# A change to a kernel

A Trainium2 kernel in Tile. Each change is traced through the code before it is run; then its result is given, and at the end why.

## The inputs

From the reference program:

~~~python
kernel_name = 'mk_conv_attn_hybrid_d2_conv_nchw128_c3f0bf'
~~~

The reference program's inputs, by name, type and shape:

~~~text
x: float32 [4, 128, 64, 64]
L0_conv_Wq: float32 [2, 4, 32, 128]
L0_conv_Wk: float32 [2, 4, 32, 128]
L0_conv_Wv: float32 [2, 4, 32, 128]
L0_conv_Wo: float32 [2, 4, 128, 32]
L0_conv_cpe_w: float32 [128, 1, 3, 3]
L0_conv_cpe_b: float32 [128]
L0_conv_ln_g: float32 [1, 128, 1, 1]
L0_conv_ln_b: float32 [1, 128, 1, 1]
L1_attn_W: float32 [384, 128]
L1_attn_b: float32 [384]
L1_ffn_W: float32 [128, 128]
L1_ffn_V: float32 [128, 128]
L1_ffn_gamma: float32 [128]
L1_ffn_beta: float32 [128]
~~~

## The kernel

This version passes the check below. Parts that the changes do not touch are left out, as marked.

~~~python
import math
from contextlib import ExitStack
import concourse.bass as bass
import concourse.tile as tile
from concourse import mybir
from concourse.masks import make_identity
from concourse._compat import with_exitstack
F32 = mybir.dt.float32
BF16 = mybir.dt.bfloat16
AF = mybir.ActivationFunctionType
ALU = mybir.AluOpType
AX = mybir.AxisListType
PSUM = bass.MemoryType.PSUM
P = 128
B, H, W = 4, 64, 64
T = H * W
WS = 16
NB = H // WS
WT = WS * WS
BR, HEADS, HD = 2, 4, 32
KR = 2
BLOCKS = ((0, 6, 0), (6, 10, 4), (10, 16, 8))
BAND = WS * W
NCH = BAND // P
BIG = 1.0e30
LAM = 0.5
SEGS = 128
SEG = T // SEGS
NH = 2 * NB
HSEGS = SEGS // NH
WARM = 11
TOL = 5e-7
TINY, HUGE = 1e-30, 1e30
QROWS = 4
NQT = WS // QROWS
QT = QROWS * WS
QKEY0 = (0, 2, 6, 8)
@with_exitstack
def conv_attn_hybrid(ctx: ExitStack, tc: tile.TileContext, ins: dict, out: bass.AP):
    nc = tc.nc
    fast = ExitStack()
    const = fast.enter_context(tc.tile_pool(name="const", bufs=1))
    dram = fast.enter_context(tc.tile_pool(name="dram", bufs=1, space=bass.MemoryType.DRAM))
    dram4 = fast.enter_context(tc.tile_pool(name="dram4", bufs=4, space=bass.MemoryType.DRAM))
    resd = [dram.tile([P, 2 * NB, BAND // 2], F32, name=f"resd{b}") for b in range(B)]
    def loaded(name, shape, dt=F32, src=None, eng=None):
        t = const.tile(shape, dt, name=name)
        (eng or nc.sync).dma_start(t, ins[name] if src is None else src)
        return t
    ident = const.tile([P, P], F32, name="ident")
    make_identity(nc, ident)
    ones = const.tile([P, P], F32, name="ones")
    nc.vector.memset(ones, 1.0)
    zeros = const.tile([P, P], BF16, name="zeros")
    nc.vector.memset(zeros, 0.0)
    causal = const.tile([P, P], F32, name="causal")
# ... lines 57 to 66 left out
    mhalf = const.tile([P, NCH], F32, name="mhalf")
    nc.vector.memset(mhalf, -0.5)
    ln_g = loaded("ln_g", [P, 1], eng=nc.scalar)
    ln_b = loaded("ln_b", [P, 1], eng=nc.scalar)
    cpe_w = loaded("cpe_w", [P, 9], eng=nc.scalar)
    cpe_b = loaded("cpe_b", [P, 1], eng=nc.scalar)
    wqT = loaded("wqT", [P, BR * P], eng=nc.scalar)
    wkT = loaded("wkT", [P, BR * P], eng=nc.scalar)
    wvT = loaded("wvT", [P, BR * P], eng=nc.scalar)
    mask_k = loaded("mask_k", [P, P], BF16, eng=nc.scalar)
    mask_q = loaded("mask_q", [P, BR * WT], BF16, eng=nc.scalar)
    pad_c = loaded("pad_c", [P, 16], eng=nc.scalar)
    woT = loaded("woT", [P, BR, P], eng=nc.scalar)
    awT = loaded("awT", [P, 3 * P], eng=nc.scalar)
    ab = loaded("ab", [P, 3], eng=nc.scalar)
    abv = loaded("abv", [P, P], src=ins["abv"].partition_broadcast(P), eng=nc.scalar)
    fwT = loaded("fwT", [P, P], eng=nc.scalar)
    fvT = loaded("fvT", [P, P], eng=nc.scalar)
    gamma = loaded("gamma", [P, 1], eng=nc.scalar)
    beta = loaded("beta", [P, 1], eng=nc.scalar)
    nc.vector.tensor_scalar(cpe_w[:, 4:5], cpe_w[:, 4:5], 1.0, None, ALU.add)
    rect = math.sqrt(1.0 + LAM * LAM * (BR - 1))
    nc.vector.tensor_scalar(woT[:, 0], woT[:, 0], 1.0 / rect, None, ALU.mult)
    nc.vector.tensor_scalar(woT[:, 1], woT[:, 1], LAM / rect, None, ALU.mult)
    ab1 = const.tile([P, 2], F32, name="ab1")
    nc.vector.tensor_scalar(ab1, ab[:, :2], 1.0, None, ALU.add)
    dmax = const.tile([P, 16], F32, name="dmax")
    nc.vector.memset(dmax, 1.0)
    dmin = const.tile([P, 16], F32, name="dmin")
    nc.vector.memset(dmin, 1.0)
    v1s = []
    for i in range(2):
        t = const.tile([P, 4, P + 1], F32, name=f"v1_{i}")
        nc.vector.memset(t, 1.0)
        v1s.append(t)
    stats = const.tile([P, B * T // 512, 6], F32, name="stats")
    wx = const.tile([P, B, NH, SEG, HSEGS], F32, name="wx")
    main = ExitStack()
    p1 = main.enter_context(tc.tile_pool(name="p1", bufs=1))
    p2 = main.enter_context(tc.tile_pool(name="p2", bufs=2))
    p3 = main.enter_context(tc.tile_pool(name="p3", bufs=3))
    px = main.enter_context(tc.tile_pool(name="px", bufs=3))
    p6 = main.enter_context(tc.tile_pool(name="p6", bufs=6))
    ps = main.enter_context(tc.tile_pool(name="ps", bufs=8, space=PSUM))
    class InOrder:
        def __init__(self, engine):
            self.engine = engine
        def __getattr__(self, name):
            op = getattr(self.engine, name)
            return lambda *a, **k: tc.keep_in_program_order(op(*a, **k))
    pe, dve, act, pool = map(InOrder, (nc.tensor, nc.vector, nc.scalar, nc.gpsimd))
    def bank():
        return ps.tile([P, 512], F32, tag="bank", name="bank")
    def run(g):
        for _ in g:
            pass
    bands = [(b, wi) for b in range(B) for wi in range(NB)]
    scale = HD ** -0.5
    def measured(pieces, eps):
        n = len(pieces)
        st = p3.tile([P, 4, 6], F32, tag="st", name="st")
        mv = p3.tile([P, 4, 2], F32, tag="mv", name="mv")
        for j, piece in enumerate(pieces):
            dve.bn_stats(st[:, j, :], piece)
        for j in range(n):
            dve.bn_aggr(mv[:, j, :], st[:, j, :])
        rs = p3.tile([P, 4], F32, tag="rs", name="rs")
        pool.tensor_scalar(rs[:, :n], mv[:, :n, 1], eps, 1.0, ALU.add, ALU.mult)
        pool.tensor_tensor(rs[:, :n], rs[:, :n], mhalf[:, :n], ALU.pow)
        return pieces, mv, rs
    def normed(found, tiles, tag):
        pieces, mv, rs = found
        xn = tiles.tile([P, 4, P], F32, tag=tag, name=tag)
        for j, piece in enumerate(pieces):
            dve.tensor_scalar(
                xn[:, j, :], piece, mv[:, j, 0:1], rs[:, j : j + 1], ALU.subtract, ALU.mult
            )
        return xn
    def turned(xn, j0, n):
        tps = bank()
        for j in range(n):
            pe.transpose(tps[:, j * P : (j + 1) * P], xn[:, j0 + j, :], ident)
        return tps
    xin = {}
    ypads = {}
    y2s = {}
    heads = {}
    def load_head(n):
        b, wi = bands[n]
        heads[n] = p1.tile([P, P], F32, tag="head", name="head")
        nc.sync.dma_start(heads[n], ins["xt"][b, wi, :, 0, :])
    def load(n):
        b, wi = bands[n]
        xin[n] = p3.tile([P, NCH, P], F32, tag="xin", name="xin")
        nc.sync.dma_start(xin[n], ins["xt"][b, wi])
    def padded(n):
        if n not in ypads:
            ypads[n] = p2.tile([P, WS + 2, W + 2], F32, tag="ypad", name="ypad")
        return ypads[n]
    def norm_rows(n):
        b, wi = bands[n]
        y = padded(n)
        below = wi < NB - 1
        first, end = (0 if wi == 0 else 1), NCH + below
        def evict(dst, src):
            act.activation(dst, src, AF.Identity, bias=ln_b, scale=ln_g)
        groups = [(0, 4), (4, 8), (8, 9)] if wi == 0 else [(1, 5), (5, end)]
        found = None
        for g in range(len(groups) + 1):
            if g:
                j0, j1 = groups[g - 1]
                xn = normed(found, p2, "xf")
            if g < len(groups):
                found = measured(
                    [xin[n][:, j, :] if j < NCH else heads.pop(n + 1) for j in range(*groups[g])],
                    1e-6,
                )
            if g:
                rows = turned(xn, 0, j1 - j0)[:, : (j1 - j0) * P]
                rows = rows.rearrange("p (r w) -> p r w", w=W)
                k1 = min(2 * j1 + 1, WS + 2)
                evict(y[:, 2 * j0 + 1 : k1, 1 : W + 1], rows[:, : k1 - 2 * j0 - 1, :])
                if j1 > NCH:
                    evict(padded(n + 1)[:, 1:3, 1 : W + 1], rows[:, 2 * (NCH - j0) :, :])
            yield
        ks = slice(1, WS + 1 + below)
        pool.tensor_copy(y[:, ks, 0:1], y[:, ks, 1:2])
        pool.tensor_copy(y[:, ks, W + 1 :], y[:, ks, W : W + 1])
        if wi == 0:
            pool.tensor_copy(y[:, 0, :], y[:, 1, :])
        if below:
            pool.tensor_copy(padded(n + 1)[:, 0, :], y[:, WS, :])
        else:
            pool.tensor_copy(y[:, WS + 1, :], y[:, WS, :])
    def taps(y2, y, c0, width):
        for tap in range(9):
            dy, dx = divmod(tap, 3)
            src = y[:, dy : dy + WS, c0 + dx : c0 + dx + width]
            if tap == 0:
                act.activation(y2, src, AF.Identity, bias=cpe_b, scale=cpe_w[:, 0:1])
            else:
                dve.scalar_tensor_tensor(
                    y2, src, cpe_w[:, tap : tap + 1], y2, ALU.mult, ALU.add
                )
            if tap % 8:
                yield
    def convolve_first():
        y = ypads.pop(0)
        for half in range(2):
            y2w = p2.tile([P, 2, WT], F32, tag="y2w", name="y2w")
            for k in range(2):
                y2 = y2w[:, k, :].rearrange("p (r c) -> p r c", c=WS)
                run(taps(y2, y, (2 * half + k) * WS, WS))
            y2s[0, half] = y2w
    def convolve(n, half):
        y = ypads[n] if half == 0 else ypads.pop(n)
        y2 = p2.tile([P, WS, 2 * WS], F32, tag="y2", name="y2")
        yield from taps(y2, y, half * 2 * WS, 2 * WS)
        y2w = p2.tile([P, 2, WT], F32, tag="y2w", name="y2w")
        act.copy(
            y2w.rearrange("p n (r c) -> p n r c", c=WS),
            y2.rearrange("p r (n c) -> p n r c", c=WS),
        )
        y2s[n, half] = y2w
    def window_inputs(w, n, wj):
        y2 = y2s[n, wj // 2][:, wj % 2, :]
        for name, wT in (("q", wqT), ("k", wkT)):
            pps = bank()
            for br in range(BR):
                pe.matmul(
                    pps[:, br * WT : (br + 1) * WT],
                    wT[:, br * P : (br + 1) * P],
                    y2,
                    start=True,
                    stop=True,
                )
            w[name] = p2.tile([P, BR * WT], F32, tag=name, name=name)
            act.copy(w[name], pps)
            yield
        vps = bank()
        v_sb = p2.tile([P, 3, BR * P], F32, tag="v_sb", name="v_sb")
        for e in range(2):
            pe.matmul(
                vps[:, e * 256 : (e + 1) * 256],
                y2[:, e * P : (e + 1) * P],
                wvT,
                start=True,
                stop=True,
            )
        act.copy(v_sb[:, 0::2, :], vps.rearrange("p (e t) -> p e t", e=2))
        nc.sync.dma_start(v_sb[:64, 1, :], v_sb[64:, 0, :])
        nc.sync.dma_start(v_sb[64:, 1, :], v_sb[:64, 2, :])
        w["v"] = v_sb
        yield
    pieces = [(br, n) for br in range(BR) for n in range(len(BLOCKS))]
    def spans(br, n):
        r0, r1, key0 = BLOCKS[n]
        return slice(br * WT + r0 * WS, br * WT + r1 * WS), br * WT + key0 * WS
    def logits(w):
        sps = [bank() for _ in range(HEADS)]
        for h in range(HEADS):
            rows = slice(h * HD, (h + 1) * HD)
            pe.matmul(sps[h], mask_k[rows], mask_q[rows], start=True, stop=False)
        for br, n in pieces:
            cols, k0 = spans(br, n)
            for h in range(HEADS):
                rows = slice(h * HD, (h + 1) * HD)
                pe.matmul(
                    sps[h][:, cols],
                    w["k"][rows, k0 : k0 + P],
                    w["q"][rows, cols],
                    start=False,
                    stop=(br, n) == pieces[-1],
                )
        for h in range(HEADS):
            es = p2.tile([P, BR * WT], F32, tag=f"es{h}", name=f"es{h}")
            act.activation(es, sps[h], AF.Exp, scale=scale)
            w["es", h] = es
    def weighted(w):
        ops, dps = bank(), bank()
        for h in range(HEADS):
            rows = slice(h * HD, (h + 1) * HD)
            pe.matmul(dps[rows], ones[:, :HD], w["es", h], start=True, stop=True)
        den = p1.tile([P, BR * WT], F32, tag="den", name="den")
        act.copy(den, dps)
        dc = p2.tile([P, 16], F32, tag="dc", name="dc")
        nc.sync.dma_start(dc, den[::HD, :])
        yield
        for br, n in pieces:
            cols, _ = spans(br, n)
            for h in range(HEADS):
                rows = slice(h * HD, (h + 1) * HD)
                c0 = br * P + h * HD
                pe.matmul(
                    ops[rows, cols],
                    w["v"][:, n, c0 : c0 + HD],
                    w["es", h][:, cols],
                    start=(br, n) == pieces[0],
                    stop=(br, n) == pieces[-1],
                )
        o_sb = p1.tile([P, BR * WT], F32, tag="o_sb", name="o_sb")
        act.copy(o_sb, ops)
        dve.tensor_tensor(dc, dc, pad_c, ALU.add)
        rc = p2.tile([P, 16], F32, tag="rc", name="rc")
        dve.reciprocal(rc, dc)
        dve.tensor_tensor(dmax, dmax, dc, ALU.max)
        dve.tensor_tensor(dmin, dmin, dc, ALU.min)
        rd = dram4.tile([HEADS, BR * WT], F32, tag="rd", name="rd")
        nc.sync.dma_start(rd.rearrange("h (a e) -> (h a) e", e=16), rc)
        rden = p1.tile([P, BR * WT], F32, tag="rden", name="rden")
        nc.sync.dma_start(rden, rd.unsqueeze(1).to_broadcast([HEADS, HD, BR * WT]))
        w["o"], w["rden"] = o_sb, rden
        yield
    oTs = {}
    def scaled(n, wj, w):
        if wj == 0:
            oTs[n] = p1.tile([P, BR, WS, W], F32, tag="oT", name="oT")
        pool.tensor_tensor(
            oTs[n][:, :, :, wj * WS : (wj + 1) * WS],
            w["o"].rearrange("p (a r c) -> p a r c", a=BR, c=WS),
            w["rden"].rearrange("p (a r c) -> p a r c", a=BR, c=WS),
            ALU.mult,
        )
    states = {}
    class Half:
        def __init__(self, n, s):
            self.n, self.s = n, s
            self.b, self.hb = bands[n][0], 2 * bands[n][1] + s
    def output0(h):
        oT = oTs[h.n].rearrange("p a r c -> p a (r c)")
        h.x = px.tile([P, 4, P], F32, tag="x1", name="x1")
        yps = bank()
        for j in range(4):
            t = slice((4 * h.s + j) * P, (4 * h.s + j + 1) * P)
            for br in range(BR):
# ... lines 342 to 347 left out
                )
        dve.tensor_tensor(
            h.x,
            yps.rearrange("p (j c) -> p j c", c=P),
# ... lines 352 to 354 left out
        if h.s == 1:
            del oTs[h.n], xin[h.n]
    def measure(h):
        h.found = measured([h.x[:, j, :] for j in range(4)], 1e-5)
    def norm(h):
        h.xn = normed(h.found, p3, "xn")
    def turn(h):
        h.xl = p2.tile([P, 512], F32, tag="xl", name="xl")
        act.copy(h.xl, turned(h.xn, 0, 4))
    def feature(h, m):
        zps = bank()
        pe.matmul(zps, awT[:, m * P : (m + 1) * P], h.xl, start=True, stop=True)
        low = p2.tile([P, 512], F32, tag="low", name="low")
        act.activation(low, zps, AF.Exp, bias=ab[:, m : m + 1])
        f = p2.tile([P, 512], F32, tag=f"f{m}", name=f"f{m}")
        dve.tensor_scalar(low, low, 1.0, None, ALU.min)
        dve.scalar_tensor_tensor(f, zps, ab1[:, m : m + 1], low, ALU.add, ALU.max)
        return f
    def queries(h):
        h.qT = feature(h, 0)
    def keys(h):
        h.kT = feature(h, 1)
    def values(h):
# ... lines 378 to 386 left out
        h.v1 = v1s[h.s]
        dve.tensor_tensor(
            h.v1[:, :, :P],
            vvps.rearrange("p (j d) -> p j d", d=P),
# ... lines 391 to 393 left out
    def turn_keys(h):
        tps = bank()
        for j in range(4):
            pe.transpose(tps[:, j * P : (j + 1) * P], h.kT[:, j * P : (j + 1) * P], ident)
        h.k1 = p2.tile([P, 512], F32, tag="k1", name="k1")
        act.copy(h.k1, tps)
    def scores(h):
        aps = bank()
        for j in range(4):
            c = slice(j * P, (j + 1) * P)
            pe.matmul(aps[:, c], h.kT[:, c], h.qT[:, c], start=True, stop=True)
        h.aT = p2.tile([P, 4, P], F32, tag="aT", name="aT")
        dve.tensor_tensor(
            h.aT,
            aps.rearrange("p (j d) -> p j d", d=P),
            causal.unsqueeze(1).to_broadcast([P, 4, P]),
            ALU.mult,
        )
    def accumulate(h):
        h.states = [states.get(h.b)]
        for e in range(2):
# ... lines 415 to 421 left out
            for d in ds:
                new = p6.tile([P, P + 1], F32, tag="state", name="state")
                if h.states[-1] is None:
                    dve.tensor_copy(new, d)
                else:
                    dve.tensor_tensor(new, h.states[-1], d, ALU.add)
                h.states.append(new)
        states[h.b] = h.states.pop()
    def attend(h, e):
        nps = bank()
# ... lines 432 to 444 left out
        rd = p3.tile([P, 2, 1], F32, tag="rd", name="rd")
        dve.tensor_scalar(rd, nv[:, :, P:], 1e-6, None, ALU.add)
        dve.reciprocal(rd, rd)
        for i in range(2):
            x = h.x[:, 2 * e + i, :]
            dve.scalar_tensor_tensor(x, nv[:, i, :P], rd[:, i, :], x, ALU.mult, ALU.add)
    def keep(h):
        rs = p1.tile([P, SEG, HSEGS], F32, tag="rs_o", name="rs_o")
        act.copy(rs, turned(h.x, 0, 4).rearrange("p (k s) -> p s k", s=SEG))
        nc.sync.dma_start(resd[h.b][:, h.hb], rs.rearrange("p s k -> p (s k)"))
    def turn_last(h):
        h.xl = p2.tile([P, 512], F32, tag="xl2", name="xl2")
        act.copy(h.xl, turned(h.xn, 0, 4))
    def product(h):
        wps = bank()
        pe.matmul(wps, fwT, h.xl, start=True, stop=True)
        act.copy(wx[:, h.b, h.hb], wps.rearrange("p (k s) -> p s k", s=SEG))
        dve.bn_stats(
            stats[:, h.b * NH + h.hb, :], wx[:, h.b, h.hb].rearrange("p s k -> p (s k)")
        )
    def layer1(n, last):
        a, c = Half(n, 0), Half(n, 1)
        y, z = last
        order = [
            (keep, z), (norm, z), None,
            (product, y), None,
            (output0, a), (measure, a), None,
            (turn_last, z), None,
            (output0, c), (norm, a), (measure, c), None,
            (turn, a), None,
            (product, z), (norm, c), None,
            (queries, a), None,
            (keys, a), None,
            (turn, c), None,
            (values, a), None,
            (queries, c), None,
            (scores, a), None,
            (keys, c), None,
            (turn_keys, a), None,
            (values, c), None,
            (accumulate, a), None,
            (turn_keys, c), None,
            (attend, a, 0), None,
            (attend, a, 1), (measure, a), None,
            (scores, c), (keep, a), (norm, a), None,
            (accumulate, c), None,
            (turn_last, a), (attend, c, 0), None,
            (attend, c, 1), (measure, c), None,
        ]
        for what in order:
            if what is None:
                yield
            elif what[1] is not None:
                what[0](*what[1:])
        halves[n] = a, c
    halves = {}
    def layer1_end(y, z):
        norm(z)
        product(y)
        yield
        keep(z)
        turn_last(z)
        yield
        product(z)
    places = [(n, wj) for n in range(len(bands)) for wj in range(NB)]
    def front(n):
        yield from norm_rows(n)
        if bands[n][1]:
            yield
        for half in range(2):
            yield from convolve(n, half)
            yield
    load(0)
    load_head(1)
    load(1)
    run(norm_rows(0))
    convolve_first()
    windows = {0: {}}
    run(window_inputs(windows[0], 0, 0))
    ahead, behind = iter(()), iter(())
    steps = {4, 7, 8, 9, *range(11, 24), 0, 1, 2}
    def between(i, gap):
        nonlocal ahead
        next(behind, None)
        if i < len(places):
            n, wj = places[i]
            if 6 * wj + gap in steps:
                next(ahead, None)
            if (wj, gap) == (0, 2):
                run(ahead)
                ahead = front(n + 1) if n + 1 < len(bands) else iter(())
    for i in range(len(places) + 2):
        if i < len(places):
            n, wj = places[i]
            if wj == 0 and n + 1 < len(bands) and bands[n + 1][1] < NB - 1:
                load_head(n + 2)
            logits(windows[i])
        if 2 <= i:
            m, wjm = places[i - 2]
            scaled(m, wjm, windows.pop(i - 2))
            if wjm == NB - 1:
                run(behind)
                behind = layer1(m, halves.pop(m - 1, (None, None)))
        between(i, 0)
        if i < len(places) and wj == 1 and n + 2 < len(bands):
            load(n + 2)
        sums = weighted(windows[i - 1]) if 1 <= i <= len(places) else iter(())
        for gap in (1, 2):
            next(sums, None)
            between(i, gap)
        run(sums)
        inputs = iter(())
        if i + 1 < len(places):
            windows[i + 1] = {}
            inputs = window_inputs(windows[i + 1], *places[i + 1])
        for gap in (3, 4, 5):
            next(inputs, None)
            between(i, gap)
        run(inputs)
    run(behind)
    run(layer1_end(*halves.pop(len(bands) - 1)))
    main.close()
    sp = fast.enter_context(tc.tile_pool(name="sp", bufs=1))
    rec = ExitStack()
    ring = rec.enter_context(tc.tile_pool(name="ring", bufs=3))
    ps_r = rec.enter_context(tc.tile_pool(name="ps_r", bufs=3, space=PSUM))
    ps_m = rec.enter_context(tc.tile_pool(name="ps_m2", bufs=2, space=PSUM))
    res = sp.tile([P, B, NH, SEG, HSEGS], F32, name="res")
# ... lines 573 to 576 left out
    mv = sp.tile([P, 2], F32, name="mv")
    nc.vector.bn_aggr(mv, stats.rearrange("p n s -> p (n s)"))
    sc = sp.tile([P, 1], F32, name="sc")
    nc.gpsimd.tensor_scalar(sc, mv[:, 1:2], 1e-5, 1.0, ALU.add, ALU.mult)
    nc.gpsimd.tensor_tensor(sc, sc, mhalf[:, :1], ALU.pow)
    nc.vector.tensor_tensor(sc, sc, gamma, ALU.mult)
    shift = sp.tile([P, 1], F32, name="shift")
    nc.vector.tensor_tensor(shift, mv[:, 0:1], sc, ALU.mult)
    nc.vector.tensor_tensor(shift, beta, shift, ALU.subtract)
    NG = 2
    GB = B // NG
    GC = GB * SEGS
    def seeded(g, s):
        bk = ps_r.tile([P, 512], F32, tag=f"bank{g}", name=f"bank{g}")
        nc.vector.tensor_scalar(
            bk[:, :GC].rearrange("p (b n k) -> p b n k", n=NH, k=HSEGS),
            wx[:, g * GB : (g + 1) * GB, :, s, :],
            sc,
            shift,
            ALU.mult,
            ALU.add,
        )
        return bk[:, :GC]
    idle = sp.tile([P, 1], F32, name="idle")
    nc.scalar.activation(idle, ones[:, :1], AF.Sigmoid)
    for g in range(NG):
        for _ in range(3):
            bk = ps_r.tile([P, 512], F32, tag=f"bank{g}", name=f"bank{g}")
# ... lines 605 to 607 left out
    warm = [sp.tile([P, GB, SEGS + 1], F32, name=f"warm{g}") for g in range(NG)]
    spare = [sp.tile([P, GB, SEGS + 1], F32, name=f"spare{g}") for g in range(NG)]
    for g in range(NG):
        nc.gpsimd.memset(warm[g][:, :, 0:1], 0.0)
    for s in range(SEG - WARM, SEG):
        for g in range(NG):
            z = seeded(g, s)
            now, was = (warm[g], spare[g]) if (SEG - 1 - s) % 2 == 0 else (spare[g], warm[g])
            if s > SEG - WARM:
                nc.tensor.matmul(
# ... lines 618 to 623 left out
    for s in range(SEG):
        ys = ring.tile([P, B * SEGS], F32, tag="ys", name="ys")
# ... lines 626 to 631 left out
        ot = ring.tile([P, B, NH, HSEGS], F32, tag="ot", name="ot")
# ... lines 633 to 636 left out
    okc = sp.tile([P, NG + 1], F32, name="okc")
    for g in range(NG):
        d = sp.tile([P, GB, SEGS], F32, tag="d", name="d", bufs=2)
# ... lines 640 to 648 left out
    okp = ps_m.tile([P, 512], F32, tag="bank", name="bank")
    nc.tensor.matmul(okp[:1, : NG + 1], ones[:, :1], okc, start=True, stop=True)
    oks = sp.tile([1, 1], F32, name="oks")
    nc.vector.tensor_reduce(oks, okp[:1, : NG + 1], AX.X, ALU.add)
    bad = sp.tile([1, 1], mybir.dt.int32, name="bad")
# ... lines 654 to 660 left out
def general(ctx: ExitStack, tc: tile.TileContext, ins: dict, out: bass.AP):
    nc = tc.nc
    const = ctx.enter_context(tc.tile_pool(name="gconst", bufs=1))
    ident = const.tile([P, P], F32, name="ident")
    make_identity(nc, ident)
    ident16 = const.tile([P, P], BF16, name="ident16")
    nc.vector.tensor_copy(ident16, ident)
    ones = const.tile([P, P], F32, name="ones")
    nc.vector.memset(ones, 1.0)
    mean_col = const.tile([P, 1], F32, name="mean_col")
    nc.vector.memset(mean_col, 1.0 / P)
    center = const.tile([P, P], F32, name="center")
    nc.vector.tensor_scalar(center, ident, -1.0 / P, None, ALU.add)
    causal = const.tile([P, P], F32, name="causal")
# ... lines 675 to 684 left out
    eps6 = const.tile([P, 1], F32, name="eps6")
    nc.vector.memset(eps6, 1e-6)
    eps5 = const.tile([P, 1], F32, name="eps5")
    nc.vector.memset(eps5, 1e-5)
    def loaded(name, shape, dt=F32, src=None, eng=None):
        t = const.tile(shape, dt, name=name)
        (eng or nc.sync).dma_start(t, ins[name] if src is None else src)
        return t
    wqT = loaded("wqT", [P, BR * P])
    wkT = loaded("wkT", [P, BR * P])
    wvT = loaded("wvT", [P, BR * P])
    ln_b = loaded("ln_b", [P, 1])
    ln_g = loaded("ln_g", [P, P], src=ins["ln_g"].rearrange("p o -> (p o)").partition_broadcast(P))
    cpe_w = loaded("cpe_w", [P, 9])
    cpe_b = loaded("cpe_b", [P, 1])
    band = const.tile([P, NQT, 4, P], BF16, name="band")
# ... lines 701 to 703 left out
    pad_top = loaded("pad_top", [P, NQT], eng=nc.scalar)
    woT = loaded("woT", [P, 2, P], src=ins["wo2T"], eng=nc.scalar)
    awT = loaded("awT", [P, 3 * P], eng=nc.scalar)
    ab = loaded("ab", [P, 3], eng=nc.scalar)
    abv = loaded("abv", [P, P], src=ins["abv"].partition_broadcast(P), eng=nc.scalar)
    fwT = loaded("fwT", [P, P], eng=nc.scalar)
    fvT = loaded("fvT", [P, P], eng=nc.scalar)
    gamma = loaded("gamma", [P, 1], eng=nc.scalar)
    beta = loaded("beta", [P, 1], eng=nc.scalar)
    nc.vector.tensor_scalar(cpe_w[:, 4:5], cpe_w[:, 4:5], 1.0, None, ALU.add)
    rect = math.sqrt(1.0 + LAM * LAM * (BR - 1))
    nc.vector.tensor_scalar(woT[0:64], woT[0:64], 1.0 / rect, None, ALU.mult)
    nc.vector.tensor_scalar(woT[64:128], woT[64:128], LAM / rect, None, ALU.mult)
    qbd = []
    for i in range(2):
        t = const.tile([P, BR, NQT, HEADS, QT], F32, name=f"qbd{i}")
        nc.gpsimd.memset(t, 0.0)
        qbd.append(t)
    res = const.tile([P, B, T], F32, name="res")
    rs3 = const.tile([P, B, T // P], F32, name="rs3")
    stats = const.tile([P, B * T // 512, 6], F32, name="stats")
    awTc = const.tile([P, 3 * P], F32, name="awTc")
    fwTc = const.tile([P, P], F32, name="fwTc")
    fwc = const.tile([P, P], F32, name="fwc")
    main = ExitStack()
    p2 = main.enter_context(tc.tile_pool(name="g_p2", bufs=2))
    p3 = main.enter_context(tc.tile_pool(name="g_p3", bufs=3))
    ps_s = main.enter_context(tc.tile_pool(name="g_ps_s", bufs=2, space=PSUM))
    ps_t = main.enter_context(tc.tile_pool(name="g_ps_t", bufs=2, space=PSUM))
    ps_m = main.enter_context(tc.tile_pool(name="g_ps_m", bufs=4, space=PSUM))
    def bank(pool=ps_m, tag="bank"):
        return pool.tile([P, 512], F32, tag=tag, name=tag)
# ... lines 736 to 743 left out
    def spread(rstd, n, rows, pool):
        diag = pool.tile([P, 512], F32, tag="diag", name="diag")
        for j in range(n):
            nc.gpsimd.tensor_scalar(
                diag[:, j * P : (j + 1) * P], ident, rstd[j], 1.0, ALU.mult, ALU.mult
            )
        bc = bank()
        nc.tensor.matmul(bc[:, : n * P], rows, diag[:, : n * P], start=True, stop=True)
        return bc
    def rstd_of(vps, rstd, n, eps):
        std = p2.tile([P, 16], F32, tag="std", name="std")
        nc.scalar.activation(std[:, :n], vps[:, :n], AF.Sqrt, bias=eps)
        nc.vector.reciprocal(rstd, std[:, :n])
    def variance(vps, at, src, n, keep=None):
        cps = bank()
        nc.tensor.matmul(cps[:, : n * P], center, src, start=True, stop=True)
        if keep is not None:
            nc.vector.tensor_copy(keep, cps[:, : n * P])
        sq = p2.tile([P, 512], F32, tag="sq", name="sq")
        nc.scalar.activation(sq[:, : n * P], cps[:, : n * P], AF.Square)
# ... lines 764 to 771 left out
    def norm_band(b, wi):
        x_t = p2.tile([P, WS + 2, W], F32, tag="x_t", name="x_t")
# ... lines 774 to 778 left out
        if hi < r1:
            nc.sync.dma_start(x_t[:, WS + 1 :, :], ins["x"][b, :, H - 1 : H, :])
        xf = x_t.rearrange("p r w -> p (r w)")
        ypad = p2.tile([P, WS + 2, W + 2], F32, tag="ypad", name="ypad")
        vps = bank()
        xc = p2.tile([P, 3, 384], F32, tag="xc", name="xc")
        for g in range(3):
            variance(vps, 3 * g, xf[:, g * 384 : (g + 1) * 384], 3, keep=xc[:, g, :])
        rstd = p2.tile([P, 16], F32, tag="rstd", name="rstd")
        rstd_of(vps, rstd[:, :9], 9, eps6)
# ... lines 789 to 803 left out
    def window_inputs(wj, ypad, qb):
        y2 = p2.tile([P, WT], F32, tag="y2", name="y2")
        y2v = y2.rearrange("p (r c) -> p r c", c=WS)
        for tap in range(9):
            dy, dx = divmod(tap, 3)
            src = ypad[:, dy : dy + WS, wj * WS + dx : wj * WS + dx + WS]
            if tap == 0:
                nc.vector.tensor_scalar(
                    y2v, src, cpe_w[:, 0:1], cpe_b, ALU.mult, ALU.add
                )
            else:
                nc.vector.scalar_tensor_tensor(
                    y2v, src, cpe_w[:, tap : tap + 1], y2v, ALU.mult, ALU.add
                )
        qps = bank()
        kps = bank()
        for br in range(BR):
            cols = slice(br * WT, (br + 1) * WT)
            nc.tensor.matmul(qps[:, cols], wqT[:, br * P : (br + 1) * P], y2, start=True, stop=True)
            nc.tensor.matmul(kps[:, cols], wkT[:, br * P : (br + 1) * P], y2, start=True, stop=True)
        for h in range(HEADS):
            rows = slice(h * HD, (h + 1) * HD)
            for br in range(BR):
                o, i = qb[rows, br, :, h, :], qps[rows, br * WT : (br + 1) * WT]
                i = i.rearrange("p (a q) -> p a q", q=QT)
                if br == 0:
                    nc.vector.tensor_copy(o, i)
                else:
                    nc.scalar.copy(o, i)
        k_sb = p2.tile([P, BR, WT], F32, tag="k_sb", name="k_sb")
        nc.scalar.copy(k_sb.rearrange("p a t -> p (a t)"), kps)
        v_sb = p2.tile([P, NQT, BR * P], F32, tag="v_sb", name="v_sb")
        for half in range(2):
            vps = bank()
            for e in range(2):
                k0 = QKEY0[2 * half + e] * WS
                nc.tensor.matmul(
                    vps[:, e * 256 : (e + 1) * 256], y2[:, k0 : k0 + P], wvT, start=True, stop=True
                )
            nc.scalar.copy(v_sb[:, 2 * half : 2 * half + 2, :].rearrange("p a t -> p (a t)"), vps)
        den = p2.tile([P, NQT, 4], F32, tag="den", name="den")
        nm = p2.tile([P, NQT, 4], F32, tag="nm", name="nm")
        return dict(qb=qb, k_sb=k_sb, v_sb=v_sb, den=den, nm=nm, attnT=[])
    def attend(w, a):
# ... lines 848 to 852 left out
        for i in range(4):
            br, pr = divmod(i, 2)
            nc.tensor.matmul(
                sps[:, i * P : (i + 1) * P],
# ... lines 857 to 862 left out
        mx = p3.tile([P, 4], F32, tag="mx", name="mx")
# ... lines 864 to 867 left out
        es = p3.tile([P, 4, P], F32, tag="es", name="es")
# ... lines 869 to 878 left out
    def turn(w, es):
        tps = bank(ps_t, "tps")
        for i in range(4):
            nc.tensor.transpose(tps[:, i * P : (i + 1) * P], es[:, i, :], ident)
        at = p3.tile([P, 4, P], F32, tag="at", name="at", bufs=5)
        nc.vector.tensor_copy(at.rearrange("p i q -> p (i q)"), tps)
        w["attnT"].append(at)
    def window_output(b, wi, wj, x_t, w):
        den, nm, v_sb, attnT = w["den"], w["nm"], w["v_sb"], w["attnT"]
        e0 = p2.tile([P, NQT, 4], F32, tag="e0", name="e0")
# ... lines 889 to 894 left out
        for half in range(2):
            aps = bank()
            for e in range(2):
                a = 2 * half + e
                for i in range(4):
                    c0 = e * 256 + i * 64
                    nc.tensor.matmul(
                        aps[:, c0 : c0 + 64],
                        attnT[a][:, i, :],
                        v_sb[:, a, i * 64 : (i + 1) * 64],
# ... lines 905 to 908 left out
            o_sb = p2.tile([P, 8, HD], F32, tag="o_sb", name="o_sb")
            for g in range(2):
                rows = slice(g * 64, (g + 1) * 64)
                r = den[rows, 2 * half : 2 * half + 2, :].rearrange("p a i -> p (a i)")
                nc.vector.tensor_tensor(
                    o_sb[rows],
# ... lines 915 to 918 left out
            for e in range(2):
                a = 2 * half + e
                nc.tensor.transpose(
                    oTps[:, a * P : (a + 1) * P],
# ... lines 923 to 925 left out
        oT = p2.tile([P, 2, NQT, QT], F32, tag="oT", name="oT")
        nc.scalar.copy(oT, oTps.rearrange("p (a g q) -> p g a q", g=2, q=QT))
        yps = bank()
        for g in range(2):
            nc.tensor.matmul(
                yps[:, :WT],
                woT[:, g, :],
                oT[:, g].rearrange("p a q -> p (a q)"),
                start=g == 0,
                stop=g == 1,
            )
        cols = slice(wj * WS, (wj + 1) * WS)
        nc.vector.tensor_tensor(
            res[:, b, wi * BAND : (wi + 1) * BAND].rearrange("p (r c) -> p r c", c=W)[:, :, cols],
            yps[:, :WT].rearrange("p (r c) -> p r c", c=WS),
            x_t[:, 1 : WS + 1, cols],
            ALU.add,
        )
    running = {}
    def linear_attention(b, wi):
# ... lines 946 to 950 left out
        rstd = p2.tile([P, 16], F32, tag="rstd", name="rstd")
        rstd_of(vps, rstd[:, :8], 8, eps5)
        yield
        for s in range(2):
            t0 = wi * BAND + s * 512
            tok = res[:, b, t0 : t0 + 512]
            bc = spread([rstd[:, 4 * s + j : 4 * s + j + 1] for j in range(4)], 4, ones, p2)
            xl = p2.tile([P, 512], F32, tag="xl", name="xl")
            nc.vector.tensor_tensor(xl, tok, bc, ALU.mult)
            qk = []
            for m in range(2):
                zps = bank()
                nc.tensor.matmul(zps, awTc[:, m * P : (m + 1) * P], xl, start=True, stop=True)
                low = p2.tile([P, 512], F32, tag="low", name="low")
                nc.vector.tensor_scalar(low, zps, ab[:, m : m + 1], 0.0, ALU.add, ALU.min)
                f = p2.tile([P, 512], F32, tag=f"f{m}", name=f"f{m}")
# ... lines 967 to 969 left out
                qk.append(f)
            yield
            qT, kT = qk
            v1 = p2.tile([P, 4, P + 1], F32, tag="v1", name="v1")
# ... lines 974 to 988 left out
            )
            yield
            ktps = bank(ps_t, "tps")
            for j in range(4):
                nc.tensor.transpose(ktps[:, j * P : (j + 1) * P], kT[:, j * P : (j + 1) * P], ident)
            k1 = p2.tile([P, 512], F32, tag="k1", name="k1")
# ... lines 995 to 999 left out
            aT = p2.tile([P, 4, P], F32, tag="aT", name="aT")
# ... lines 1001 to 1005 left out
            )
            yield
            yps = bank(ps_t, "tps")
            for j in range(4):
# ... lines 1010 to 1018 left out
                new = p2.tile([P, P + 1], F32, tag="state", name="state")
                if state is None:
                    nc.vector.tensor_copy(new, dps[:, : P + 1])
                else:
                    nc.vector.tensor_tensor(new, state, dps[:, : P + 1], ALU.add)
                state = new
                rd = p3.tile([P, 1], F32, tag="rd", name="rd")
                nc.vector.tensor_scalar(rd, nps[:, P : P + 1], 1e-6, None, ALU.add)
                nc.vector.reciprocal(rd, rd)
                yt = p2.tile([P, P], F32, tag="yt", name="yt")
                nc.vector.tensor_scalar(yt, nps[:, :P], rd, None, ALU.mult)
                nc.tensor.transpose(yps[:, c], yt, ident)
            nc.vector.tensor_tensor(tok, tok, yps, ALU.add)
            yield
        running[b] = state
        vps = bank()
# ... lines 1035 to 1037 left out
        rstd_of(vps, rs3[:, b, 8 * wi : 8 * wi + 8], 8, eps5)
        yield
        for s in range(2):
            t0 = wi * BAND + s * 512
            j0 = 8 * wi + 4 * s
            bc = spread([rs3[:, b, j0 + j : j0 + j + 1] for j in range(4)], 4, ones, p2)
            xl = p2.tile([P, 512], F32, tag="xl", name="xl")
            nc.vector.tensor_tensor(xl, res[:, b, t0 : t0 + 512], bc, ALU.mult)
            wps = bank()
            nc.tensor.matmul(wps, fwTc, xl, start=True, stop=True)
            nc.vector.bn_stats(stats[:, (b * T + t0) // 512, :], wps)
            yield
    bands = [(b, wi) for b in range(B) for wi in range(H // WS)]
    places = [(n, wj) for n in range(len(bands)) for wj in range(W // WS)]
    normed = {0: norm_band(*bands[0])}
    windows = {0: window_inputs(0, normed[0][1], qbd[0])}
    behind = iter(())
    late = None
    for g in range(NQT * len(places) + 1):
        i, a = divmod(g, NQT)
        done = late and (*late, windows[late[0]]["es"])
        if i < len(places):
            attend(windows[i], a)
            late = (i, a)
        if done:
            di, da, es = done
            turn(windows[di], es)
            if da == NQT - 1:
                n, wj = places[di]
                window_output(*bands[n], wj, normed[n][0], windows.pop(di))
                if wj == W // WS - 1:
                    for _ in behind:
                        pass
                    behind = linear_attention(*bands[n])
        if i < len(places):
            n, wj = places[i]
            if a == 1 and wj == 1 and n + 1 < len(bands):
                normed[n + 1] = norm_band(*bands[n + 1])
            if a == 1 and i + 1 < len(places):
                m, wjm = places[i + 1]
                windows[i + 1] = window_inputs(wjm, normed[m][1], qbd[(i + 1) % 2])
            next(behind, None)
    for _ in behind:
        pass
    main.close()
    sp = ctx.enter_context(tc.tile_pool(name="g_sp", bufs=2))
    ps_r = ctx.enter_context(tc.tile_pool(name="g_ps_r", bufs=2, space=PSUM))
    ps_m = ctx.enter_context(tc.tile_pool(name="ps_m2", bufs=2, space=PSUM))
    mv = sp.tile([P, 2], F32, name="mv")
    nc.vector.bn_aggr(mv, stats.rearrange("p n s -> p (n s)"))
    sc = sp.tile([P, 1], F32, name="sc")
    nc.scalar.activation(sc, mv[:, 1:2], AF.Sqrt, bias=eps5)
    nc.vector.reciprocal(sc, sc)
    nc.vector.tensor_tensor(sc, sc, gamma, ALU.mult)
    shift = const.tile([P, 1], F32, name="shift")
    nc.vector.tensor_tensor(shift, mv[:, 0:1], sc, ALU.mult)
    nc.vector.tensor_tensor(shift, beta, shift, ALU.subtract)
    nc.vector.tensor_scalar(fwc, fwc, sc, None, ALU.mult)
    wps = ps_m.tile([P, 512], F32, tag="bank", name="bank")
    nc.tensor.transpose(wps[:, :P], fwc, ident)
    fws = const.tile([P, P], F32, name="fws")
    nc.vector.tensor_copy(fws, wps[:, :P])
    NB = T // P
    def inputs_of(tb):
        diag = sp.tile([P, 512], F32, tag="diag", name="diag")
# ... lines 1103 to 1111 left out
        bc = ps_m.tile([P, 512], F32, tag="bank", name="bank")
        nc.tensor.matmul(bc, ones, diag, start=True, stop=True)
        xl = sp.tile([P, P, B], F32, tag="xl", name="xl")
# ... lines 1115 to 1121 left out
        rps = ps_r.tile([P, P, B], F32, tag="rps", name="rps")
# ... lines 1123 to 1133 left out
    for tb in range(NB):
        rps = nxt
        if tb + 1 < NB:
            nxt = inputs_of(tb + 1)
        ys = sp.tile([P, P, B], F32, tag="ys", name="ys", bufs=3)
# ... lines 1139 to 1145 left out
        ot = sp.tile([P, B, SEG, P // SEG], F32, tag="ot", name="ot")
# ... lines 1147 to 1172 left out
def _masks():
    import numpy as np
    keys = np.zeros((HEADS, HD, P), np.float32)
    for k in range(P):
        keys[:, k // WS, k] = 1.0
        keys[:, 8 + k % WS, k] = 1.0
    queries = np.zeros((HEADS, HD, BR, WT), np.float32)
    pad = np.zeros((1, BR, WT), np.float32)
    for r0, r1, key0 in BLOCKS:
        for q in range(r0 * WS, r1 * WS):
            r, c = divmod(q, WS)
            for i in range(8):
                queries[:, i, :, q] = 0.0 if abs(key0 + i - r) <= KR else -BIG
            for j in range(WS):
                queries[:, 8 + j, :, q] = 0.0 if abs(j - c) <= KR else -BIG
# ... lines 1188 to 1190 left out
    return keys.reshape(P, P), queries.reshape(P, BR * WT), np.tile(pad.reshape(HD, 16), (HEADS, 1))
def kernel(**inputs):
# ... lines 1193 to 1196 left out
    def get(name):
        return np.asarray(inputs[name])
# ... lines 1199 to 1231 left out
    for name, a in arrays.items():
        a = np.ascontiguousarray(a)
        sent[f"in_{name}"] = a
        ins[name] = nc.dram_tensor(
            f"in_{name}", a.shape, mybir.dt.from_np(a.dtype), kind="ExternalInput"
        ).ap()
    out = nc.dram_tensor("out_0", (SEG, P, B, SEGS), F32, kind="ExternalOutput").ap()
# ... lines 1239 to 1243 left out
~~~

## The check

Each version is built for the chip and then run in the instruction-level simulator with its race detector on. The run must end, and the outputs must be finite and agree with the reference within bounds. A version can fail by a data race, a semaphore race, a deadlock, NaN or inf, wrong values, a read of memory that it has not written, or a refusal by the build. The simulator fills memory that was never written with NaN and refuses most reads of bytes that still belong to an earlier tile. Tile gives a tile its slot at its first write; tiles of one tag take their slots in the order in which the code first writes them, while other ready work may be reordered; a deadlock over slots is found when the kernel is built.

## Change 1, to the kernel above

~~~diff
--- before.py
+++ after.py
@@ -124,13 +124,13 @@
     scale = HD ** -0.5
     def measured(pieces, eps):
         n = len(pieces)
-        st = p3.tile([P, 4, 6], F32, tag="st", name="st")
-        mv = p3.tile([P, 4, 2], F32, tag="mv", name="mv")
+        st = p6.tile([P, 4, 6], F32, tag="st", name="st")
+        mv = p6.tile([P, 4, 2], F32, tag="mv", name="mv")
         for j, piece in enumerate(pieces):
             dve.bn_stats(st[:, j, :], piece)
         for j in range(n):
             dve.bn_aggr(mv[:, j, :], st[:, j, :])
-        rs = p3.tile([P, 4], F32, tag="rs", name="rs")
+        rs = p6.tile([P, 4], F32, tag="rs", name="rs")
         pool.tensor_scalar(rs[:, :n], mv[:, :n, 1], eps, 1.0, ALU.add, ALU.mult)
         pool.tensor_tensor(rs[:, :n], rs[:, :n], mhalf[:, :n], ALU.pow)
         return pieces, mv, rs
@@ -173,15 +173,15 @@
         groups = [(0, 4), (4, 8), (8, 9)] if wi == 0 else [(1, 5), (5, end)]
         found = None
         for g in range(len(groups) + 1):
-            if g:
-                j0, j1 = groups[g - 1]
-                xn = normed(found, p2, "xf")
+            before = found
             if g < len(groups):
                 found = measured(
                     [xin[n][:, j, :] if j < NCH else heads.pop(n + 1) for j in range(*groups[g])],
                     1e-6,
                 )
             if g:
+                j0, j1 = groups[g - 1]
+                xn = normed(before, p2, "xf")
                 rows = turned(xn, 0, j1 - j0)[:, : (j1 - j0) * P]
                 rows = rows.rearrange("p (r w) -> p r w", w=W)
                 k1 = min(2 * j1 + 1, WS + 2)
@@ -198,30 +198,26 @@
             pool.tensor_copy(padded(n + 1)[:, 0, :], y[:, WS, :])
         else:
             pool.tensor_copy(y[:, WS + 1, :], y[:, WS, :])
-    def taps(y2, y, c0, width):
+    def taps(y2, y, c0, width, each):
         for tap in range(9):
             dy, dx = divmod(tap, 3)
             src = y[:, dy : dy + WS, c0 + dx : c0 + dx + width]
             if tap == 0:
                 act.activation(y2, src, AF.Identity, bias=cpe_b, scale=cpe_w[:, 0:1])
             else:
-                dve.scalar_tensor_tensor(
-                    y2, src, cpe_w[:, tap : tap + 1], y2, ALU.mult, ALU.add
-                )
-            if tap % 8:
+                dve.scalar_tensor_tensor(y2, src, cpe_w[:, tap : tap + 1], y2, ALU.mult, ALU.add)
+            if tap % each == 0:
                 yield
-    def convolve_first():
-        y = ypads.pop(0)
-        for half in range(2):
-            y2w = p2.tile([P, 2, WT], F32, tag="y2w", name="y2w")
-            for k in range(2):
-                y2 = y2w[:, k, :].rearrange("p (r c) -> p r c", c=WS)
-                run(taps(y2, y, (2 * half + k) * WS, WS))
-            y2s[0, half] = y2w
+    def convolve_first(wj):
+        half, k = divmod(wj, 2)
+        if k == 0:
+            y2s[0, half] = p2.tile([P, 2, WT], F32, tag="y2w", name="y2w")
+        y2 = y2s[0, half][:, k, :].rearrange("p (r c) -> p r c", c=WS)
+        run(taps(y2, ypads.pop(0) if wj == NB - 1 else ypads[0], wj * WS, WS, 8))
     def convolve(n, half):
         y = ypads[n] if half == 0 else ypads.pop(n)
         y2 = p2.tile([P, WS, 2 * WS], F32, tag="y2", name="y2")
-        yield from taps(y2, y, half * 2 * WS, 2 * WS)
+        yield from taps(y2, y, half * 2 * WS, 2 * WS, 1 + half)
         y2w = p2.tile([P, 2, WT], F32, tag="y2w", name="y2w")
         act.copy(
             y2w.rearrange("p n (r c) -> p n r c", c=WS),
@@ -306,6 +302,7 @@
                 )
         o_sb = p1.tile([P, BR * WT], F32, tag="o_sb", name="o_sb")
         act.copy(o_sb, ops)
+        yield
         dve.tensor_tensor(dc, dc, pad_c, ALU.add)
         rc = p2.tile([P, 16], F32, tag="rc", name="rc")
         dve.reciprocal(rc, dc)
@@ -466,8 +463,8 @@
         a, c = Half(n, 0), Half(n, 1)
         y, z = last
         order = [
-            (keep, z), (norm, z), None,
-            (product, y), None,
+            (keep, z), None,
+            (norm, z), (product, y), None,
             (output0, a), (measure, a), None,
             (turn_last, z), None,
             (output0, c), (norm, a), (measure, c), None,
@@ -486,10 +483,10 @@
             (turn_keys, c), None,
             (attend, a, 0), None,
             (attend, a, 1), (measure, a), None,
-            (scores, c), (keep, a), (norm, a), None,
-            (accumulate, c), None,
-            (turn_last, a), (attend, c, 0), None,
-            (attend, c, 1), (measure, c), None,
+            (scores, c), (keep, a), None,
+            (accumulate, c), (norm, a), None,
+            (attend, c, 0), None,
+            (turn_last, a), (attend, c, 1), (measure, c), None,
         ]
         for what in order:
             if what is None:
@@ -507,32 +504,26 @@
         yield
         product(z)
     places = [(n, wj) for n in range(len(bands)) for wj in range(NB)]
-    def front(n):
-        yield from norm_rows(n)
-        if bands[n][1]:
-            yield
-        for half in range(2):
-            yield from convolve(n, half)
-            yield
+    def front():
+        for n in range(1, len(bands)):
+            yield from norm_rows(n)
+            if bands[n][1]:
+                yield
+            for half in range(2):
+                yield from convolve(n, half)
+                yield
     load(0)
     load_head(1)
     load(1)
     run(norm_rows(0))
-    convolve_first()
+    convolve_first(0)
     windows = {0: {}}
     run(window_inputs(windows[0], 0, 0))
-    ahead, behind = iter(()), iter(())
-    steps = {4, 7, 8, 9, *range(11, 24), 0, 1, 2}
+    ahead, behind = front(), iter(())
     def between(i, gap):
-        nonlocal ahead
+        if i < len(places) and (i % NB or gap in (0, 5)) and (i or gap):
+            next(ahead, None)
         next(behind, None)
-        if i < len(places):
-            n, wj = places[i]
-            if 6 * wj + gap in steps:
-                next(ahead, None)
-            if (wj, gap) == (0, 2):
-                run(ahead)
-                ahead = front(n + 1) if n + 1 < len(bands) else iter(())
     for i in range(len(places) + 2):
         if i < len(places):
             n, wj = places[i]
@@ -541,11 +532,12 @@
             logits(windows[i])
         if 2 <= i:
             m, wjm = places[i - 2]
-            scaled(m, wjm, windows.pop(i - 2))
             if wjm == NB - 1:
                 run(behind)
                 behind = layer1(m, halves.pop(m - 1, (None, None)))
         between(i, 0)
+        if 2 <= i:
+            scaled(m, wjm, windows.pop(i - 2))
         if i < len(places) and wj == 1 and n + 2 < len(bands):
             load(n + 2)
         sums = weighted(windows[i - 1]) if 1 <= i <= len(places) else iter(())
@@ -553,6 +545,8 @@
             next(sums, None)
             between(i, gap)
         run(sums)
+        if i < NB - 1:
+            convolve_first(i + 1)
         inputs = iter(())
         if i + 1 < len(places):
             windows[i + 1] = {}
~~~

### Trace

1. The diff, in order.
- `measured`: `st`, `mv`, `rs` move from `p3` to `p6`, 3 to 6 buffers.
- `norm_rows`: `measured` of group g now comes before `normed` of group g-1, through `before`.
- `taps`: new parameter `each`, yielding when `tap % each == 0`.
- `convolve_first(wj)`: one window per call; `ypads.pop(0)` only at `wj == 3`. Tags `ypad` and `y2w`, both in `p2` (2 slots).
- `convolve`: passes `1 + half`.
- `weighted`: one more `yield`, after `o_sb`.
- `layer1`: `norm` and `turn_last` shift between steps.
- `front()`: one generator over bands 1 to 15; `between` steps it by a new condition.
- Main loop: `scaled` moves after `between(i, 0)`; `convolve_first(i + 1)` runs after `run(sums)` for i = 0, 1, 2.

2. `measured`: does the growth matter? Each extra buffer holds 96 + 32 + 16 payload bytes per partition, so three buffers add 432 bytes. Small; no sum is needed. The lifetimes only gain slots.

3. `norm_rows`: could `before` be stale or missing? With groups (1,5),(5,9), trip 0 has `before = None` and `if g` false; trip 1 has group 0's result; trip 2 has group 1's. Each `normed` receives its own `mv` and `rs`. `heads.pop(n + 1)` is still called once, in the last group, and the popped tile stays in `pieces`. Closed.

4. Step count. Does `front` deliver `y2s` in time? `norm_rows` plus the conditional yield gives 4 yields for either kind of band. Half 0 with `each = 1` gives 9 + 1 and half 1 with `each = 2` gives taps 0, 2, 4, 6, 8, that is 5 + 1. The total is 20. `between` supplies 2 steps when `i % 4 == 0` (gaps 0 and 5) and 6 otherwise, also 20 per four places.
The first step of band 1 falls at (0,5), because (0,0) fails `(i or gap)`. Steps 2 to 7 fall at i = 1, 8 to 13 at i = 2, 14 to 19 at i = 3, and 20 at (4,0).
Step 14 at (3,0) sets `y2s[1, 0]`; `window_inputs` for place 4 runs later in i = 3. Step 20 at (4,0) sets `y2s[1, 1]`; place 6 asks for it at i = 5. The last band, 15, ends at (60,0), and later calls give None. The data arrive in time.

5. `y2w` slots: band 1's half 0 is first written at (3,0), in the slot of `y2s[0, 0]`, whose last reader is `window_inputs` of place 1, emitted at i = 0. Half 1 at (4,0) replaces `y2s[0, 1]`, last read at i = 2 for place 3. For band 0, `convolve_first(1)`, `(2)`, `(3)` run at i = 0, 1, 2, each just before the inputs of that window. Nothing is read before its write.

6. `ypad` slots: are both slots free when a third band's tile is first written? `norm_rows(0)` writes `ypads[0]`, and by `evict(padded(n + 1)[:, 1:3, ...])` also `ypads[1]`. With `bufs=2` both are taken. `ypads[2]` is first written in `norm_rows(1)`, where `if j1 > NCH:` holds for group (5,9), 9 > 8. That is trip g = 2, band 1's third step. By step 4 it comes at `between(1, 1)`.

7. Who still uses `ypads[0]` then? At (1,1), `convolve_first(0)` and `(1)` have been emitted. `convolve_first(2)` is emitted at i = 1 after `run(sums)`, past gap 2, and `convolve_first(3)` at i = 2. Both begin with `act.activation(y2, src, AF.Identity, ...)`, whose `src` is `ypads[0]`. The release of that slot therefore waits for activations emitted after the evict that needs the slot.

8. Could the scheduler run those later activations first? `evict` is `act.activation`, and `act` is an `InOrder` wrapper that gives each instruction to `tc.keep_in_program_order`. The two taps use the same wrapper. So the evict into `ypads[2]` must precede the tap 0 of `convolve_first(2)` and `(3)` on the scalar engine, while it cannot take its slot until those taps have read `ypads[0]`. The Trainium skill's PSUM page also states that the ScalarE queue is strict FIFO, so no hardware reordering breaks this cycle.

9. Does another line open a slot? `padded` calls `p2.tile` with tag `ypad` and no `bufs` override, and `p2` is opened with `bufs=2`. The diff leaves both alone. `ypads[1]` is live until band 1's convolutions, steps 5 to 19. In the old code `convolve_first()` read all four windows before the loop, so the slot was free. The new split removes that order. The cycle is real.

10. Is it only the start? For a middle band, `ypads[n + 2]` is first written at (4n + 1, 1). The last reader of `ypads[n]` for n ≥ 1 is tap 8 of half 1, step 19 of band n, at (4n - 1, 5). That is earlier, so the steady state closes; only band 0 fails.

11. `scaled` after `between(i, 0)`: may `output0` read `oTs` too early? `layer1` emits `keep` at gap 0, `norm` and `product` at gap 1, and `output0(a)` at gap 2. `scaled` for wj = 3 is emitted before gap 1. `scaled` also precedes `weighted(windows[i - 1])`, so the single `o_sb` and `rden` are read before their successors. The `oT` slot: `output0(c)` of band n - 1 is fifth, at (4n + 1, 4), and `scaled(n, 0)` comes at i = 4n + 2. No cycle.

12. `weighted` and `layer1`: three yields now exist, and `run(sums)` finishes `rc`, `rd`, `rden` in the same i. `norm(z)` still precedes `turn_last(z)`, and `norm(a)` precedes `turn_last(a)`. The printed lines keep each producer ahead. `output0`, `values`, `accumulate` and `attend` are partly left out; nothing here rests on their hidden lines.

13. Weighing: the only fault found is the slot cycle on `ypad`, fixed by emission order and so met on every schedule. It arises while slots are allotted, before any data could be wrong. The forecast is a deadlock found at the build, between the evict into `ypads[2]` and the band 0 taps still to come on the same engine.

Verdict before the run: it deadlocks (chance of passing: 4 in 100).

### Result

The version deadlocked.

~~~text
DeadlockException: Deadlock detected!
Tile xin_907 (needed by I-908, InstDMACopy from kernel.py::161) is waiting for a slot of tag 'xin' (without tag= or offset=, a tile's tag is its name) of pool 'p3' (bufs=3); all of that tag's slots are held by xin_149, xin_153, xin_394.
Tile head_2130 (needed by I-2131, InstDMACopy from kernel.py::157) is waiting for a slot of tag 'head' (without tag= or offset=, a tile's tag is its name) of pool 'p1' (bufs=1); all of that tag's slots are held by head_722.
Tile ypad_417 (needed by I-418, InstActivation from kernel.py::116) is waiting for a slot of tag 'ypad' (without tag= or offset=, a tile's tag is its name) of pool 'p2' (bufs=2); all of that tag's slots are held by ypad_155, ypad_216.
If the tiles on a line above must be live at the same time, raise bufs= for their tag or give some of them another tag.
  line 1233, in kernel: with tile.TileContext(nc) as tc:
~~~

## Trying a fix

Steps 6 to 8 found this: `ypad_417` is `ypads[2]`, I-418 its evict through the wrapper at line 116, `ypad_155` and `ypad_216` bands 0 and 1. `xin_907` and `head_2130` wait downstream. All band 0 taps must be emitted before (1,1).

~~~diff
--- before.py
+++ after.py
@@ -546,6 +546,4 @@
             between(i, gap)
         run(sums)
-        if i < NB - 1:
-            convolve_first(i + 1)
         inputs = iter(())
         if i + 1 < len(places):
@@ -553,4 +551,6 @@
             inputs = window_inputs(windows[i + 1], *places[i + 1])
         for gap in (3, 4, 5):
+            if i == 0:
+                convolve_first(gap - 2)
             next(inputs, None)
             between(i, gap)
~~~

Windows 1, 2 and 3 are now convolved at gaps 3, 4 and 5 of place 0, so band 0's slot has its last reader before the evict at (1,1). Window 1 still precedes its inputs, and both `y2w` slots are free until (3,0). No space is added. Counts for `xin`, `head`, `oT` and `x1` close on the printed lines; the left-out lines and a data fault hidden by the deadlock remain the risk. Chance of passing: 86 in 100.

The patched version passed the check.

The run confirms the cure: the patched version passes with two `ypad` slots; it was not run on a chip. It gives up the spread of windows 2 and 3 over i = 1 and 2. "must be emitted before (1,1)" is too strong: a third slot, if it fits, would also break the cycle. "both `y2w` slots are free until (3,0)" is false: band 0 fills them, and band 1 first claims one at (3,0).

## Why change 1 failed

Tile frees a slot only when every accessor of the old tile is done. A write that waits for a slot therefore cannot stand ahead of a read of the old tile on an engine whose order `tc.keep_in_program_order` pins. Before the change, `convolve_first()` ran wholly before the loop, so every read of band 0's tile preceded that write.

On a chip. The build stops while the instructions are being ordered, so no program exists and nothing reaches a chip.

The trace in hindsight. The forecast was right, and steps 6 to 8 decided it. The recount agrees: 4 + 10 + 6 = 20 steps per band, and 432 added payload bytes per partition. Step 10's steady state is supported by the patched version, which keeps the new stepping and moves only band 0's windows. One slip in step 3 changes nothing: `heads.pop(n + 1)` is not called when `wi` is 3, since `end` is then `NCH`. The result adds waits on `xin` and `head` that the trace did not name; they are likely downstream. The finding rested on no left-out line.

To carry over. When a change spreads a tile's reads over a loop in an in-order engine's stream, find the first write that needs that tile's slot, with `bufs` counted, and check that every read of the old tile on that engine is written before it, and that on another in-order engine no such read stands behind work that needs that write. Test the first iterations apart from the steady state.
